# A change to a kernel

A Trainium2 kernel in raw Bass. Each change is traced through the code before it is run; then its result is given, and at the end why.

## The inputs

The reference program's inputs, by name, type and shape:

~~~text
L0_attn_x: float32 [4, 1024, 256]
L0_attn_W_theta: float32 [64, 256]
L0_attn_W_phi: float32 [64, 256]
L0_attn_W_g: float32 [256, 256]
L0_ffn_ln1_w: float32 [256]
L0_ffn_ln2_w: float32 [256]
L0_ffn_wqkv: float32 [384, 256]
L0_ffn_wo: float32 [256, 256]
L0_ffn_gate_w: float32 [8, 256]
L0_ffn_w13: float32 [8, 1024, 256]
L0_ffn_w2: float32 [8, 256, 512]
~~~

## The kernel

This version passes the check below. Parts that the changes do not touch are left out, as marked.

~~~python
from collections import deque
from contextlib import ExitStack
import numpy as np
import concourse.bass as bass
from concourse import mybir
F32 = mybir.dt.float32
BF16 = mybir.dt.bfloat16
I32 = mybir.dt.int32
U32 = mybir.dt.uint32
ALU = mybir.AluOpType
ACT = mybir.ActivationFunctionType
AX = mybir.AxisListType
P = 128
NBATCH, SEQ, D = 4, 1024, 256
KD = D // P
TPB = SEQ // P
NTILE = NBATCH * TPB
LATENT = 64
NH, NKV, HD = 16, 4, 16
GRP = NH // NKV
QK = (NH + NKV) * HD
QKV = (NH + 2 * NKV) * HD
NE, TOPK, FFN = 8, 2, 512
KF = FFN // P
EPS = 1e-5
CH = 512
QR = SEQ // CH
TPR = CH // P
THETA = 10000.0
HK = NKV * HD // 2
KPARTS = (3, 2, 1)
STACK = sum(KPARTS) * HD
NMAX = 2
NPACK = 1 + GRP
MASKED = -1e38
NSTACK = 3
GROUPS = ((0,), (1,), (2,), (3,))
RW = D + 2
NOWHERE = 1 << 20
PAD_BLOCKS = 4
NBLK, NYOUT, NLABEL = 4, 3, 8
NSLOT, NGATED = 4, 4
LAST = len(GROUPS) - 1
def split_rows():
    blocks, left = [], [0]
    for gi, g in enumerate(GROUPS):
        n = left[-1] + TOPK * len(g) * SEQ
        blocks.append((n + NE * (P - 1)) // P if gi == LAST else -(-(n - NE * (P - 1)) // P))
        left.append(n - blocks[-1] * P)
    return blocks, left[:-1]
NB, LEFT = split_rows()
NLEFT = max(LEFT) // P
assert all(n in (0, NLEFT * P) for n in LEFT)
MOST = 16
assert all(LEFT[gi] + len(g) * SEQ <= MOST * P for gi, g in enumerate(GROUPS))
WORK = [(gi, c) for gi in range(len(GROUPS)) for c in range(NB[gi])]
STAGED = sum(NB[:2])
HEAD_GROUPS = [(b, g) for b in range(NBATCH) for g in range(NKV)]
def max_units(r):
    if r:
        return [(jj, hh, 1, CH, (jj + 1) * P) for jj in range(TPR) for hh in range(GRP)]
    units = []
    for jj in range(TPR):
        w = (jj + 1) * P
        nh = GRP if jj < 2 else 2
        units += [(jj, h0, nh, w if jj < 2 else CH, w) for h0 in range(0, GRP, nh)]
    return units
def max_banks(r, u):
    return 1 if not r and max_units(r)[u][0] == 0 else 2
def heads_in(r, kt):
    n = min(GRP, CH // (CH - max(kt * P - r * CH, 0)))
    return n, range(0, GRP, n)
KEYS = ((0, 1, 2, 3), (4, 0, 5, 1, 6, 2, 7, 3))
def all_scored(b, g, r, kt):
    return ("score", b, g, r, kt, heads_in(r, kt)[1][-1])
RSQRT_STEPS = 11
NORM1_STEPS, NORM2_STEPS, NORM3_STEPS = RSQRT_STEPS + 2, RSQRT_STEPS + 3, RSQRT_STEPS + 1
HALF = TPB // 2
def gram_steps(b):
    return KD if b else TPB
PROJECT_DUE = ((-900, -800), (-2, 24), (8, 36), (20, 48))
def route_steps(gi):
    return 14, 3 + 1 + 3 + 2 * (gi > 0) + 4 + (2 if gi == LAST else 13) + 6 + (0 if not gi else 8 if gi == LAST else 14), 3
def scatter_steps(gi):
    return new_rows(gi) + [("scatter", gi, TOPK, c) for c in range(NLEFT * (gi > 0))]
def new_rows(gi):
    return [("scatter", gi, s, c) for s in range(TOPK) for c in range(len(GROUPS[gi]) * TPB)]
LATENCY, COLD, FIRST_ROWS = 0.05, 0.1, 4.0
DRAIN = {"PE": 0.15, "DVE": 0.08, "ACT": 0.11, "POOL": 0.04, "SP": 0.1}
LANDING = {"load_x": 7.0, "x1_store": 5.0, "x1_load": 6.0, "split_store": 3.2, "stack": 3.5, "maxT": 2.0, "pack": 3.0, "recip_store": 3.5, "spread": 8.0, "base_store": 4.0,
           "fill": 6.0, "carry": 7.0, "w13": 8.0, "w2": 8.0, "scatter": 4.5, "fetch": 5.0, "down": 3.5}
WORK_OF = {
    "weights": (("SP", 8.5),), "pair": (("PE", 1.9), ("ACT", 0.5)), "prepare": (("DVE", 2.0),),
    "load_x": (("SP", 1.0),), "stats": (("DVE", 0.33),), "aggr": (("DVE", 0.07),), "norm1": (("DVE", 0.08),), "xn": (("ACT", 0.49),),
    "xnT": (("PE", 0.44), ("ACT", 0.49)), "square": (("PE", 1.8), ("ACT", 0.49)), "x1": (("PE", 1.77), ("DVE", 0.61)),
# ... lines 96 to 108 left out
        took = ("PE", 0.865 * TPB / gram_steps(at[0]))
# ... lines 110 to 116 left out
        columns = CH + w if r else nh * w
# ... lines 118 to 130 left out
ENGINES = ("PE", "DVE", "ACT", "POOL", "SP")
RING = 7
IN_RING = ("pair", "xnT", "gram", "square", "x1", "hT", "v", "k_mm", "q1_mm", "q2_mm", "max", "maxT", "score", "wo", "h2T", "gate", "rank",
           "blockT", "up", "gatedT", "down")
WARM, WINDOW, WARM_TOOK, WARM_FROM = 0.8, 3.4, 0.22, 5.0
SPACING = 3.5
AHEAD = {"DVE": 1.7, "ACT": 1.9}
def plan():
    orders, steps, place = {e: [] for e in ENGINES}, [], {}
    done, count = {}, {}
    clock = dict.fromkeys(ENGINES, 0.0)
    pending = {e: {} for e in ENGINES}
# ... lines 143 to 145 left out
    NEVER = 1e9
    worked = deque()
    def chunk(b, g, r):
        return (b * NKV + g) * QR + r
    def chunk_at(m):
        return m // QR // NKV, m // QR % NKV, m % QR
    pvs = [("pv", b, g, r, kt) for b, g in HEAD_GROUPS for r in range(QR) for kt in KEYS[r]]
    pv_at = {step: m for m, step in enumerate(pvs)}
    def through(b, g):
        return [all_scored(b, g, QR - 1, last_kt[-1]), ("max", b, g, QR - 1, len(max_units(QR - 1)) - 1)]
    def gated_free(w):
        if w < STAGED:
            return [("gatedT", w - 2)] if w > 1 else []
        return [("down", w - NGATED)] if w - NGATED >= STAGED else [("gatedT", STAGED - 2)]
    def in_order(step):
        stage, b, i = step
        first = HALF // 2 if stage == "hT" else HALF
        return [(stage, b, i - 1)] if i == first else []
    def needs(step):
# ... lines 165 to 188 left out
        if stage == "gram":
            return [("xn", b, TPB - 1 if b else at[1])] + [("x1", b - 1, TPB // 2 - 1)] * (b > 0 and not at[1])
        if stage == "square":
            return [("square", b, 0), ("pair",)] if at[1] else [("gram", b, gram_steps(b) - 1)]
# ... lines 193 to 204 left out
        if stage == "v":
            return [("hT", b, TPB // 2 - 1), ("prepare",)]
        if stage in ("k_mm", "q1_mm", "q2_mm"):
            earlier = [("split", b, at[1] - 1, 2, 0)] if at[1] else [("split", b - 1, QR - 1, 2, 0)] if b else []
            return [("hT", b, 2 * at[1] + 1), ("prepare",)] + earlier + [("split", b, at[1], 0, 0)] * (stage == "q2_mm")
        if stage == "split":
            c, u, i = at[1:]
            m = (b * QR + c) * 3 + u - 2
            freed = []
            if m >= 0:
                other = (m // 3 // QR, m // 3 % QR, m % 3)
                freed = {0: [("split", *other, 2)], 1: [("split_store", *other)], 2: [("split", *other, 4)]}.get(i, [])
            return ([("split", b, c, u, i - 1)] if i else [("q2_mm", b, c) if u else ("k_mm", b, c)]) + freed
        if stage == "split_store":
# ... lines 219 to 234 left out
        if stage == "pv":
            scored = ("mask", *at) if at[3] >= at[2] * TPR else all_scored(*at)
            m = chunk(*at[:3])
            before = [pvs[pv_at[step] - 1]] if at[3] == KEYS[at[2]][0] and m else []
            packed = [("pack", *chunk_at(m - 2))] if at[3] == last_kt[at[2]] and m > 1 else []
            return [scored, ("v", b)] + before + packed
        if stage == "pack":
# ... lines 242 to 248 left out
        if stage == "spread":
            m = b * KD + at[1] - 1
            return [("recip_store", *at), ("prepare",)] + [("norm", m // KD, m % KD)] * (m >= 0)
        if stage == "norm":
            return [("spread", *at)]
# ... lines 254 to 279 left out
        if stage in ("rank", "wexp"):
            return [("route", b, route_steps(b)[0] - 1)]
        if stage == "prepare":
            return [("weights",)]
        if stage == "weight":
# ... lines 285 to 292 left out
        if stage == "fill":
            i = at[0]
            return [("prepare",)] + FILLS[max(i - 2, 0):max(i - 1, 0)]
        if stage == "w13":
            i = at[0] * NE + at[1]
# ... lines 298 to 322 left out
    FILLS = [("fill", i) for i in range(-(-NB[LAST] // PAD_BLOCKS))]
    def spread_over(first, last, steps):
        for i, step in enumerate(steps):
            yield first + (last - first) * i / max(len(steps) - 1, 1), step
    KTS = sum((r + 1) * TPR for r in range(QR))
    WHOLE = NKV * KTS
    def project(b):
# ... lines 330 to 334 left out
        steps += [(2, ("gram", b, i)) for i in range(gram_steps(b))] + [(2, ("square", b, i)) for i in range(2)]
        steps += [(3, ("xnT", b, c)) for c in range(TPB // 2)] + [(4, ("prepare",))] * (b == 0)
        for i in range(TPB // 2):
            steps += [(3, ("x1", b, i)), (5, ("stats2", b, 2 * i)), (5, ("stats2", b, 2 * i + 1))]
# ... lines 339 to 344 left out
    def close(b):
        steps = [("xhat", b, j) for j in range(TPB)]
        for j in range(TPB):
            steps += [("wo", b, j), ("square_sum", b, j)]
        steps += [("norm3", b, i) for i in range(NORM3_STEPS)]
        for c in range(TPB // 2):
            steps += [("h2", b, 2 * c), ("h2", b, 2 * c + 1), ("h2T", b, c), ("gate", b, c)]
        return steps
    def route(gi):
        hot = route_steps(gi)[0]
        return [("route", gi, i) for i in range(hot)] + [("wexp", gi), ("rank", gi)] + [("route", gi, i) for i in range(hot, sum(route_steps(gi)))]
    def sent(gi):
        steps = []
        for step in scatter_steps(gi):
            steps += [("weight", gi, step[2])] * (step[3] == 0 and step[2] < TOPK) + [step]
        return steps
    def scores():
        for n, (b, g) in enumerate(HEAD_GROUPS):
            at = n * KTS
            for r in range(QR):
                for kt in KEYS[r]:
                    for hh in heads_in(r, kt)[1]:
                        yield at, ("score", b, g, r, kt, hh)
                    at += 1
    def masks():
        for b, g in HEAD_GROUPS:
            for r in range(QR):
                for kt in [kt for kt in KEYS[r] if kt >= r * TPR]:
                    yield pv_at["pv", b, g, r, kt], ("mask", b, g, r, kt)
    def maxima():
        for n, (b, g) in enumerate(HEAD_GROUPS):
            steps = [s for r in range(QR) for s in [("max", b, g, r, u) for u in range(len(max_units(r)))] + [("maxT", b, g, r)]]
            first = len(max_units(0)) + 1 if n == 0 else 0
            yield from spread_over(-KTS, -KTS + 2, steps[:first])
            yield from spread_over((n - 1) * KTS + KTS * (n == 0), (n - 1) * KTS + 10, steps[first:])
    def stacks():
        for n, (b, g) in enumerate(HEAD_GROUPS):
            yield from spread_over((n - 1) * KTS - 6, (n - 1) * KTS, [("stack", b, g, c, qp) for c in range(QR) for qp in range(len(KPARTS))])
    def experts():
        n, steps = len(WORK), [("blockT", 0)]
        for w in range(n + 1):
            steps += [("up", w, 0)] * (w < n) + [("gatedT", w - 1)] * (0 < w <= STAGED) + [("blockT", w + 1)] * (w + 1 < n)
            steps += [("up", w, 1)] * (w < n) + [("down", w - 1)] * (w > 0)
        return [(LATER + i, s) for i, s in enumerate(steps)]
    LATER = 1e5
    END = NBATCH * WHOLE
    streams = [(iter([(-1000.0, ("weights",))]), False), (iter([(-1000.0, ("pair",))]), False), (scores(), False), (((pv_at[s] + 1, s) for s in pvs), False), (masks(), False), (maxima(), False),
               (stacks(), False), (((pv_at["pv", *chunk_at(m), last_kt[m % QR]] + 2, ("pack", *chunk_at(m))) for m in range(NBATCH * NKV * QR)), False),
               (spread_over(24, END - 50, FILLS), True),
               (iter([((b + 1.0) * WHOLE, ("base_store", b, j)) for b in range(NBATCH) for j in range(TPB)]), False),
               (iter([((b + 0.4) * WHOLE, ("x1_load", b)) for b in range(NBATCH)]), False),
               (spread_over(60, 92, [("w13", k, x) for k in range(KD) for x in range(NE)]), True), (spread_over(92, 108, [("w2", x) for x in range(NE)]), True),
               (iter([(LATER, ("fold", k, x)) for k in range(KD) for x in range(NE)]), False),
               (iter([(-1.0, ("carry", gi)) for gi in range(1, len(GROUPS))]), False), (iter([(0.0, ("ids", g[0])) for g in GROUPS[1:]]), False),
# ... lines 399 to 404 left out
        at = (g[-1] + 1) * WHOLE
        streams += [(spread_over(at + 12, at + 60, route(gi)), False), (iter([(LATER + 100 * (gi == LAST) if step[0] == "scatter" else at + 30, step) for step in sent(gi)]), False)]
    for b in range(NBATCH):
        first, last = PROJECT_DUE[b]
        steps_of = list(spread_over(first, last, project(b)))
        for n in range(11):
            streams.append((iter([(due, step) for due, (of, step) in steps_of if of == n]), False))
        streams.append((iter([(last, ("x1_store", b))]), False))
        for i in range(5):
            streams.append((spread_over(last - 8, last + 4, [("split", b, c, u, i) for c in range(QR) for u in range(3)]), False))
        streams.append((spread_over(last - 6, last + 6, [("split_store", b, c, u) for c in range(QR) for u in range(3)]), False))
        at = (b + 1) * WHOLE
        streams.append((spread_over(at, at + 12, close(b)), False))
        streams.append((spread_over(at, at + 8, [("base", b, j) for j in range(TPB)]), False))
    per_batch = {"load_x": 1, "x1_store": 1, "x1_load": 1, "stats": TPB, "aggr": TPB, "norm1": 2 * NORM1_STEPS, "xn": TPB, "xnT": TPB // 2, "gram": 0, "square": 2, "x1": TPB // 2,
                 "stats2": TPB, "aggr2": TPB, "norm2": 2 * NORM2_STEPS, "h": TPB, "hT": TPB // 2, "v": 1, "k_mm": QR, "q1_mm": QR, "q2_mm": QR,
                 "split": 15 * QR, "split_store": 3 * QR, "xhat": TPB, "wo": TPB, "base": TPB, "square_sum": TPB, "norm3": NORM3_STEPS, "h2": TPB,
                 "h2T": TPB // 2, "gate": TPB // 2}
    streams, lazy = [s for s, _ in streams], [late for _, late in streams]
    def seat(step):
        n = max_banks(*step[3:]) if step[0] == "max" else KD if step[:2] == ("gram", 0) else 1
        at = min(range(RING - n + 1), key=lambda i: max(empty[i:i + n]))
        return at, n
    def ready_at(step):
        ready = 0.0
        for s in needs(step):
            if s not in done:
                return None
            ready = max(ready, done[s] + LATENCY)
        return ready
    def keep_warm(until):
        while True:
            at = clock["PE"]
            while worked and worked[0][1] < until - WINDOW:
                worked.popleft()
            busy = sum(b - max(a, until - WINDOW) for a, b in worked)
            if at < WARM_FROM or busy > WARM * WINDOW or at + WARM_TOOK > until - 0.1:
                return
            free = [i for i in range(RING) if empty[i] + LATENCY <= at]
            if not free:
                return
            step = ("warm", count.get("warm", 0))
            count["warm"] = step[1] + 1
            orders["PE"].append(step)
            steps.append(step)
            place[step] = free[0], 1
            clock["PE"] = at + WARM_TOOK
            worked.append((at, clock["PE"]))
    heads = [next(s, None) for s in streams]
    known = [None] * len(streams)
    progress, now, sent_at = -1000.0, 0.0, 0.0
    while any(heads) or any(q for e in ENGINES for q in pending[e].values()):
        best = None
        picks = {}
        for engine in ENGINES:
            free = max(clock[engine], now)
            for queue in pending[engine].values():
                if queue:
                    ready, due, step, i = queue[0]
                    if step[0] == "up" and step[2] and ("up", step[1], 0) not in done:
                        continue
                    start = max(clock[engine], ready)
                    key = (0, due, start) if start <= free + 0.05 else (1, start, due)
                    if engine not in picks or key < picks[engine][0]:
                        picks[engine] = key, start, None, due, step, i
        for n, head in enumerate(heads):
            if head is None:
                continue
            due, step = head
            if lazy[n] and due > progress:
                continue
            if known[n] is None:
                if step[0] == "gram" and count.get("gram", 0) < sum(gram_steps(b) for b in range(step[1])) or (
                        len(step) > 1 and count.get(step[0], 0) < per_batch.get(step[0], 0) * step[1]):
                    continue
                known[n] = ready_at(step)
                if known[n] is None:
                    continue
            chain = work_of(step)
            engine = chain[0][0]
            start = max(known[n], clock[engine])
            if step[0] in IN_RING and not (step[0] == "gram" and step[2]):
                at, k = seat(step)
                start = max([start] + [empty[i] + LATENCY for i in range(at, at + k)])
                if start >= NEVER:
                    continue
            if step[0] == "scatter" and step[1] != LAST:
                start = max(start, sent_at + SPACING)
            free = max(clock[engine], now)
            if engine == "PE" and len(chain) > 1:
                other = chain[1][0]
                start = max(start, max(clock[other], now) + backlog[other] - AHEAD[other])
            key = (0, due, start) if start <= free + 0.05 else (1, start, due)
            if engine not in picks or key < picks[engine][0]:
                picks[engine] = key, start, n, due, step, 0
        for engine, pick in picks.items():
            if best is None or pick[1] < best[1][1]:
                best = engine, pick
        engine, (_, start, n, due, step, i) = best
# ... lines 504 to 510 left out
        clock[engine] = end
        if step[0] == "scatter" or step[0] == "down" and engine == "POOL":
            sent_at = start
        orders[engine].append(step)
        in_ring = step[0] in IN_RING
        if i == 0:
            steps.append(step)
            count[step[0]] = count.get(step[0], 0) + 1
            heads[n], known[n] = next(streams[n], None), None
            if in_ring and not (step[0] == "gram" and step[2]):
                place[step] = seat(step)
                for k in range(place[step][0], sum(place[step])):
                    empty[k] = NEVER
            if step[0] == "score":
                progress = due if step != through(NBATCH - 1, NKV - 1)[0] else NEVER
        else:
            pending[engine][step[0]].pop(0)
# ... lines 528 to 535 left out
        else:
            done[step] = end + DRAIN[engine] + (FIRST_ROWS if step == ("load_x", 0) else LANDING.get(step[0], 0.0))
        if in_ring and engine in ("DVE", "ACT") and all(e not in ("DVE", "ACT") for e, _ in chain[i + 1:]):
            for s in [("gram", step[1], 0)] if step[0] == "gram" else [step, ("q1_mm", *step[1:])] if step[0] == "q2_mm" else [step]:
                for k in range(place[s][0], sum(place[s])):
                    empty[k] = end + DRAIN[engine]
    assert not any(heads)
    return orders, steps, place
class Queue:
    def __init__(self, engine, sem):
        self.engine, self.sem, self.passed = engine, sem, {}
    def wait_ge(self, name, n):
        if n > self.passed.get(name, 0):
            self.passed[name] = n
            self.engine.wait_ge(self.sem[name], n)
def slot(name, depth, m, parts=1):
    return f"{name}{m % depth}", 16 * parts * (m // depth + 1)
def mega_kernel(nc, x, wtheta, wphi, wgT, ln1, ln2, wqkvT, woT, gateT, w13T, w2T,
                rope_q, rope_k, eye, tri, ids, out):
    with ExitStack() as ctx:
        orders, steps, place = plan()
        nth, last = {}, {}
        for step in steps:
            last[step[0]] = nth[step] = last.get(step[0], 0) + 1
        def sb(name, shape, dt=F32):
            return ctx.enter_context(nc.sbuf_tensor(name, shape, dt))[:]
        def carve(mem, sizes):
            at, views = 0, []
            for n in sizes:
                views.append(mem[:, at:at + n])
                at += n
            assert at <= mem.shape[1], (at, mem.shape)
            return views
        def grid(view, a):
            return view.rearrange("p (a b) -> p a b", a=a)
        w13_mem = sb("w13_mem", [P, KD * NE * 2 * FFN])
        w2_mem = sb("w2_mem", [P, NE * KF * D])
        (*sets, gram_f, gw_f, mix_f, cosT, sinT, rot1, rot2, qk32_0, qres_0, split_f, cosK) = carve(
            w13_mem, [TPB * D, TPB * D, KD * SEQ, KD * SEQ, KD * D, KD * D, KD * D, SEQ, SEQ, CH, CH, CH, CH, 2 * 3 * CH // 2, SEQ])
        xn, xnT = [grid(v, TPB) for v in sets[0:2]], [grid(v, KD) for v in sets[2:4]]
        h, hT = xn, xnT
        gram, gw, mix = grid(gram_f, KD), grid(gw_f, KD), grid(mix_f, KD)
        splits = [s.rearrange("p (s q) -> p s q", s=3) for s in (
            split_f.bitcast(BF16)[:, 0:3 * CH], split_f.bitcast(BF16)[:, 3 * CH:6 * CH])]
# ... lines 580 to 583 left out
        cosK, sinK = cosK[0:2 * HK], cosK[2 * HK:4 * HK]
        wgT_s, pairT, wqkv_s = grid(wgT_f, KD), grid(pair_f, KD), grid(wqkv_f, KD)
        x1 = [grid(x_even, TPB), grid(x_odd, TPB)]
        x1_late = sb("x1_late", [P, TPB * D]).rearrange("p (t c) -> p t c", t=TPB)
        v1 = sb("v1", [P, NBATCH * TPB * NKV * (HD + 1)]).rearrange("p (b t g c) -> p b t g c", b=NBATCH, t=TPB, g=NKV)
# ... lines 589 to 599 left out
        sums = sb("sums", [P, 2 * GRP * SEQ // P])
# ... lines 601 to 603 left out
        ln2_s = sb("ln2_s", [P, KD])
        ident = sb("ident", [P, P])
        identb = sb("identb", [P, P], BF16)
        causal = sb("causal", [P, P], BF16)
        before = sb("before", [P, P], BF16)
        onesb = sb("onesb", [P, P], BF16)
# ... lines 610 to 634 left out
        blocks = [sb(f"block{i}", [P, RW]) for i in range(NBLK)]
        blockT = [grid(sb(f"blockT{i}", [P, KD * P]), KD) for i in range(2)]
        gated = [sb(f"gated{i}", [P, FFN]) for i in range(2)]
        gatedT = [sb(f"gatedT{i}", [P, FFN]) for i in range(2)]
        def gated_of(w):
            return gated[w % 2] if w < STAGED else (gated + gatedT)[w % NGATED]
        youts = [sb(f"yout{i}", [P, D]) for i in range(NYOUT)]
        slots = [grid(m[:, i * KD * 2 * FFN:(i + 1) * KD * 2 * FFN], KD) for m in (probs_mem, stack_mem) for i in range(2)]
        assert len(slots) == NSLOT
        labels = sb("labels", [P, NLABEL * 2])
# ... lines 645 to 650 left out
        def hot(gi):
            return routing[gi][4].bitcast(BF16)[:, 0:len(GROUPS[gi]) * TPB * NE]
        def places(gi):
            nt = len(GROUPS[gi]) * TPB
            wk, wts = routing[gi][6], routing[gi][5]
            return (wk[:, 0:nt], wk[:, nt:2 * nt], routing[gi][9][:, 0:NLEFT]), (wts[:, 0:nt], wts[:, nt:2 * nt])
        psum = ctx.enter_context(nc.psum_tensor("psum", [P, 8 * CH], F32))[:]
        bank = [psum[:, i * CH:(i + 1) * CH] for i in range(8)]
        pv_bank = bank[7]
        assert all(len(g) == 1 for g in GROUPS)
        emptied = {
# ... lines 662 to 667 left out
            "up": lambda s: ("gated", nth[s]), "gatedT": lambda s: ("gatedT_out", nth[s]), "down": lambda s: ("y", nth[s])}
        turn, free = {}, {}
        for step in steps:
            if step in place:
                at, n = place[step]
                turn[step] = psum[:, at * CH:(at + n) * CH], [free[i] for i in range(at, at + n) if i in free]
                if step[0] != "warm":
                    for i in range(at, at + n):
                        free[i] = emptied[step[0]](step)
        def gram_parts(b):
            return grid(turn["gram", b, 0][0], KD)[:, :, 0:D]
        recips = nc.dram_tensor("recips", [NBATCH * KD, 2 * QR, GRP, CH], F32, kind="Internal").ap()
        parts = [nc.dram_tensor(f"qk_parts{b}", [3, QR, QK, CH], BF16, kind="Internal").ap() for b in range(NBATCH)]
        rows = [nc.dram_tensor(f"routed{i}", [n * P + (LEFT + [0])[i + 1], RW], F32, kind="Internal").ap() for i, n in enumerate(NB)]
# ... lines 682 to 685 left out
        def kview(w):
            return w.rearrange("(k p) n -> p k n", p=P)
        def q_rows(b, qp, c):
            return parts[b][qp, c, 0:NH * HD, :].rearrange("(i g h) t -> g i (h t)", g=NKV, h=GRP)
        names = ["load_eye", "load_latent", "load_wg", "load_wqkv", "load_rope", "load_tri", "load_ids", "load_ln2", "load_wo", "load_gate",
                 "x_half0", "x_half1", "x1_store", "x1_load", "set", "ids", "carry_load", *[f"stack{i}_{c}" for i in range(NSTACK) for c in range(QR)],
                 "pair_mm", "xnT_mm", "gram_mm", "square_mm", "x1_mm", "hT_mm", "v_mm", "k_mm", "q1_mm", "q2_mm", "max_mm", "maxT_mm",
                 "score_mm", "pv_mm", "wo_mm", "h2T_mm", "gate_mm", "rank_mm", "blockT_mm", "up_mm", "gatedT_mm", "down_mm",
                 "pair_out", "xnT_out", "gram_out", "square_out", "hT_out", "v_out", "split_hi", "split_mid", "exp", "pv_out", "h2T_out",
                 "weight_exp", "tanh", "gatedT_out", "stage_even", "stage_odd", "xhat", "w13", "gate_w", "square_sum",
                 "const", "wqkv", "stats", "aggr", "norm1", "xn", "x1", "stats2", "aggr2", "norm2", "h", "rope", "split_sum", "split_res", "split_lo",
                 "max", "neg", "recip", "norm", "x2", "norm3", "h2", "logits", "route", "rank_out", "weight",
                 "blockT_out", "gated", "y", "label", "mask", "base", "add_out"]
# ... lines 699 to 701 left out
        sem = {n: ctx.enter_context(nc.semaphore(n)) for n in names}
        def buffer_loaded(q, b, g, r):
            n = b * NKV + g
            for c in range(r + 1):
                q.wait_ge(f"stack{n % NSTACK}_{c}", 16 * 2 * len(KPARTS) * (n // NSTACK + 1))
        def stack_read(q, b, g):
            q.wait_ge("score_mm", nth[all_scored(b, g, QR - 1, KEYS[-1][-1])])
            q.wait_ge("max_mm", nth["max", b, g, QR - 1, len(max_units(QR - 1)) - 1])
        def attention_done(q):
            q.wait_ge("pv_mm", last["pv"])
            stack_read(q, *HEAD_GROUPS[-1])
        def landed(q, name, depth, n):
            for m in range(max(n - depth, 0), n):
                q.wait_ge(*slot(name, depth, m))
        def split_unit(b, c, u):
            return (b * QR + c) * 3 + u
        def chunk(b, g, r):
            return (b * NKV + g) * QR + r
        def scatters(gi):
            return sum(len(scatter_steps(i)) for i in range(gi + 1))
        def rows_sent(gi):
            return scatters(gi - 1) + len(new_rows(gi))
        def routed(gi, part):
            n = sum(sum(route_steps(i)) for i in range(gi))
            first, second, third = route_steps(gi)
            return n + {"hot": first, "places": first + second, "all": first + second + third}[part]
        block = ctx.enter_context(nc.Block())
        @block.sync
        def _(e):
            q = Queue(e, sem)
            def load_x(b):
                for i in range(2):
                    half = slice(i * TPB // 2, (i + 1) * TPB // 2)
                    q.wait_ge(f"x_half{i}", 16 * b)
                    if b > 1:
                        q.wait_ge("x1_store", 32 * (b - 1))
                        q.wait_ge("h", TPB * (b - 1))
                    e.dma_start(x1[b % 2][:, half], x_v[b][:, half]).then_inc(sem[f"x_half{i}"], 16)
            load_x(0)
            e.dma_start(ident, eye).then_inc(sem["load_eye"], 16)
            e.dma_start(wt_f, wtheta).then_inc(sem["load_latent"], 16)
            e.dma_start(wp_f, wphi).then_inc(sem["load_latent"], 16)
            e.dma_start(wgT_s, kview(wgT)).then_inc(sem["load_wg"], 16)
            e.dma_start(wqkv_s, kview(wqkvT)).then_inc(sem["load_wqkv"], 16)
            e.dma_start(ln1_s, ln1.rearrange("(k p) -> p k", p=P), allow_slow_non_contiguous=True).then_inc(sem["load_wqkv"], 16)
            for dst, src in ((cosT, rope_q[0]), (sinT, rope_q[1]), (cosK, rope_k[0]), (sinK, rope_k[1])):
                e.dma_start(dst, src).then_inc(sem["load_rope"], 16)
            e.dma_start(tri_in.rearrange("p (a b) -> p a b", a=2), tri).then_inc(sem["load_tri"], 16)
            e.dma_start(ids_s, ids).then_inc(sem["load_ids"], 16)
            e.dma_start(ln2_s, ln2.rearrange("(k p) -> p k", p=P), allow_slow_non_contiguous=True).then_inc(sem["load_ln2"], 16)
            e.dma_start(wo_s, kview(woT)).then_inc(sem["load_wo"], 16)
            e.dma_start(gate_s, kview(gateT)).then_inc(sem["load_gate"], 16)
            def projected():
                q.wait_ge("square_mm", last["square"])
                q.wait_ge("v_mm", last["v"])
                q.wait_ge("q2_mm", last["q2_mm"])
                q.wait_ge("split_lo", last["k_mm"] * 3)
                q.wait_ge("rope", 7 * last["k_mm"])
                landed(q, "split_store", 4, last["k_mm"] * 3)
                q.wait_ge("x1_store", 32 * NBATCH)
            for step in orders["SP"]:
                stage, *at = step
                if stage == "load_x" and at[0]:
                    load_x(at[0])
                elif stage == "x1_store":
                    b, = at
                    q.wait_ge("x1", TPB // 2 * (b + 1))
                    for i in range(2):
                        half = slice(i * TPB // 2, (i + 1) * TPB // 2)
                        e.dma_start(out_v[b][:, half], x1[b % 2][:, half]).then_inc(sem["x1_store"], 16)
                elif stage == "x1_load":
# ... lines 773 to 775 left out
                    for i in range(2):
                        half = slice(i * TPB // 2, (i + 1) * TPB // 2)
                        e.dma_start(x1_late[:, half], out_v[b][:, half]).then_inc(sem["x1_load"], 16)
                elif stage == "split_store":
# ... lines 780 to 786 left out
                elif stage == "stack":
# ... lines 788 to 794 left out
                    e.dma_start(s[to:to + nk * HD, c, 0:GRP, :].rearrange("p h t -> p (h t)"),
                                q_rows(b, qp, c)[g].unsqueeze(1).broadcast_to([HD, nk, GRP * CH])).then_inc(landing, 16)
                elif stage == "maxT":
                    b, g, r = at
# ... lines 799 to 823 left out
                elif stage == "spread":
                    b, k = at
                    m = b * KD + k
                    q.wait_ge(*slot("recips_store", 2, m))
                    q.wait_ge("const", 4)
                    q.wait_ge("norm", m)
                    q.wait_ge(*slot("spread", 2, m - 2, 2 * QR))
                    for gi in range(2):
                        for r in range(QR):
                            e.dma_start(recip_rows[gi * GRP * HD:(gi + 1) * GRP * HD, r * CH:(r + 1) * CH],
                                        recips[m][gi * QR + r].unsqueeze(1).broadcast_to([GRP, HD, CH])).then_inc(sem[f"spread{m % 2}"], 16)
                elif stage == "base_store":
                    b, j = at
# ... lines 837 to 840 left out
                elif stage == "fill":
# ... lines 842 to 845 left out
                    q.wait_ge("set", 2)
                    e.dma_start(to, pad.unsqueeze(1).broadcast_to([P, to.shape[1], RW])).then_inc(sem[f"pad_store{m % 2}"], 16)
                elif stage == "carry":
                    gi, = at
# ... lines 850 to 877 left out
        def _(e):
            q = Queue(e, sem)
            made = 0
            def setting():
                nonlocal made
                q.wait_ge("set", made)
                made += 1
# ... lines 885 to 896 left out
            setting()
            e.iota(iota, pattern=[[1, 32]], base=0, channel_multiplier=0, allow_small_or_imprecise_dtypes=True).then_inc(sem["set"], 1)
            setting()
            e.iota(iota128, pattern=[[P, MOST + 1]], base=0, channel_multiplier=0, allow_small_or_imprecise_dtypes=True).then_inc(sem["set"], 1)
            setting()
            e.memset(onesf, 1.0).then_inc(sem["set"], 1)
            setting()
            e.iota(iota_left, pattern=[[P, NLEFT]], base=0, channel_multiplier=1, allow_small_or_imprecise_dtypes=True).then_inc(sem["set"], 1)
            setting()
            e.iota(falling, pattern=[[-1, NE]], base=NE, channel_multiplier=0, allow_small_or_imprecise_dtypes=True).then_inc(sem["set"], 1)
            setting()
            e.memset(resets, 1.0).then_inc(sem["set"], 1)
# ... lines 909 to 982 left out
        def _(e):
            q = Queue(e, sem)
            for step in orders["ACT"]:
                stage, *at = step
                if stage == "pair":
                    q.wait_ge("pair_mm", 1)
                    e.activation(pairT, grid(turn[step][0], KD), ACT.Copy, scale=float(D) ** -0.5).then_inc(sem["pair_out"], 1)
                elif stage == "xn":
                    b, j = at
# ... lines 992 to 1030 left out
                elif stage == "xnT":
                    b, c = at
                    q.wait_ge("xnT_mm", nth[step])
                    if b > 1:
                        q.wait_ge("v_mm", b - 1)
                        q.wait_ge("q2_mm", QR * (b - 1))
                    e.activation(xnT[b % 2][:, :, 2 * c * P:(2 * c + 2) * P], grid(turn[step][0], KD), ACT.Copy).then_inc(sem["xnT_out"], 1)
                elif stage == "gram" and at[1] == gram_steps(at[0]) - 1:
                    q.wait_ge("gram_mm", nth[step])
                    e.activation(gram, gram_parts(at[0]), ACT.Copy).then_inc(sem["gram_out"], 1)
                elif stage == "square":
                    q.wait_ge("square_mm", nth[step])
                    e.activation((gw, mix)[at[1]], grid(turn[step][0], KD), ACT.Copy).then_inc(sem["square_out"], 1)
                elif stage == "hT":
                    b, c = at
                    q.wait_ge("hT_mm", nth[step])
                    q.wait_ge("x1_mm", TPB // 2 * (b + 1))
                    e.activation(hT[b % 2][:, :, 2 * c * P:(2 * c + 2) * P], grid(turn[step][0], KD), ACT.Copy).then_inc(sem["hT_out"], 1)
                elif stage == "v":
                    b, = at
# ... lines 1051 to 1064 left out
                elif stage == "score":
# ... lines 1066 to 1068 left out
                    q.wait_ge("pv_mm", m - 1)
                    e.activation(probs[m % 2][:, hh:hh + n, q0:CH], grid(turn[step][0][:, 0:n * (CH - q0)], n), ACT.Exp, scale=float(HD) ** -0.5).then_inc(sem["exp"], 1)
                elif stage == "pv":
                    b, g, r, kt = at
# ... lines 1073 to 1077 left out
                elif stage == "h2T":
                    q.wait_ge("h2T_mm", nth[step])
                    q.wait_ge("gate_mm", nth[step] - 1)
                    e.activation(h2T, grid(turn[step][0], KD), ACT.Copy).then_inc(sem["h2T_out"], 1)
                elif stage == "wexp":
                    gi, = at
# ... lines 1084 to 1112 left out
        def _(e):
            q = Queue(e, sem)
            made = {}
            def in_chain(name):
                q.wait_ge(name, made.get(name, 0))
                made[name] = made.get(name, 0) + 1
            def rsqrt(name, dst, a, u, w):
# ... lines 1120 to 1136 left out
            def norm1(b):
                q.wait_ge("xn", TPB * (b - 1))
                for half in range(2):
                    s, m = (v[:, b % 2][:, :, half * HALF:(half + 1) * HALF] for v in (rt, mv.rearrange("p s t c -> p s c t")))
                    q.wait_ge("aggr", TPB * b + HALF * (half + 1))
                    in_chain("norm1")
                    e.tensor_scalar(s[:, 1], m[:, 1], EPS, None, ALU.add).then_inc(sem["norm1"], 1)
                    yield
                    yield from rsqrt("norm1", s[:, 0], s[:, 1], s[:, 2], s[:, 3])
                    in_chain("norm1")
                    e.scalar_tensor_tensor(s[:, 4], m[:, 0], -1.0, s[:, 0], ALU.mult, ALU.mult).then_inc(sem["norm1"], 1)
                    yield
# ... lines 1149 to 1165 left out
            def norm3(b):
                q.wait_ge("square_sum", TPB * (b + 1))
                q.wait_ge("h2", TPB * b)
                t = rt[:, 2]
                in_chain("norm3")
                e.tensor_scalar(t[:, 1], sumsq, 1.0 / D, EPS, ALU.mult, ALU.add).then_inc(sem["norm3"], 1)
                yield
                yield from rsqrt("norm3", rstd2, t[:, 1], t[:, 2], t[:, 3])
            def route(gi):
# ... lines 1175 to 1186 left out
                def by_expert(v):
                    return v.unsqueeze(1).broadcast_to([P, nt, NE])
                def by_row(v):
                    return v.unsqueeze(2).broadcast_to([P, nt, NE])
                d, w2c = wk[:, 0:nt], wk[:, nt:2 * nt]
                for ev, lv, qv, at in ((e1v, l1, q1, lg), (e2v, l2, q2, runv)):
# ... lines 1193 to 1254 left out
                in_chain(n)
                e.tensor_tensor(jmv, cnt.unsqueeze(2).broadcast_to([P, NE, MOST]), bounds.unsqueeze(1).broadcast_to([P, NE, MOST]), beyond
                                ).then_inc(sem[n], 1)
                yield
# ... lines 1259 to 1333 left out
                if gi:
                    def of_left(v):
                        return v.unsqueeze(1).broadcast_to([P, NLEFT, NE])
                    m1, m2, m3 = (grid(v[:, 0:NLEFT * NE], NLEFT) for v in (e1, e2, tot))
                    rows_i = iota_left.unsqueeze(2).broadcast_to([P, NLEFT, NE])
                    in_chain(n)
                    e.tensor_tensor(m1, rows_i, of_left(old_first), ALU.is_ge).then_inc(sem[n], 1)
# ... lines 1341 to 1381 left out
                    yield
                acc, ended = blk[0:1, 0:nb], grid(route_mem[0:1, 0:nb * (NE - 1)], nb)
                in_chain(n)
                e.tensor_tensor(ended, iota[0:1, 0:nb].unsqueeze(2).broadcast_to([1, nb, NE - 1]), endb[0:1, 0:NE - 1].unsqueeze(1).broadcast_to([1, nb, NE - 1]), ALU.is_ge
                                ).then_inc(sem[n], 1)
                yield
# ... lines 1388 to 1394 left out
            def go_on(make, *key):
                if (make, key) not in chains:
                    chains[make, key] = make(*key)
                next(chains[make, key])
            for step in orders["DVE"]:
                stage, *at = step
                if stage == "prepare":
                    q.wait_ge("load_eye", 16)
                    e.tensor_copy(identb, ident).then_inc(sem["const"], 1)
                    q.wait_ge("load_tri", 16)
                    e.tensor_scalar(causal, tri_in[:, 0:P], MASKED, None, ALU.mult).then_inc(sem["const"], 1)
                    e.tensor_copy(before, tri_in[:, P:2 * P]).then_inc(sem["const"], 1)
                    e.memset(onesb, 1.0).then_inc(sem["const"], 1)
                    e.memset(pv_bank, 0.0).then_inc(sem["const"], 1)
                    q.wait_ge("load_wqkv", 32)
                    for k in range(KD):
# ... lines 1411 to 1427 left out
                elif stage == "x1":
# ... lines 1429 to 1431 left out
                    q.wait_ge("xn", TPB * (b + 1))
                    e.tensor_tensor(to, grid(turn[step][0], 2), to, ALU.add).then_inc(sem["x1"], 1)
                elif stage == "stats2":
                    b, j = at
# ... lines 1436 to 1445 left out
                elif stage == "k_mm":
                    b, c = at
                    cols, n, bk = slice(c * CH, (c + 1) * CH), split_unit(b, c, 0), turn[step][0]
                    lo, hi = slice(0, HK), slice(HK, 2 * HK)
                    q.wait_ge("k_mm", nth[step])
                    q.wait_ge("load_rope", 64)
# ... lines 1452 to 1455 left out
                elif stage == "q2_mm":
                    b, c = at
                    cols, n = slice(c * CH, (c + 1) * CH), split_unit(b, c, 0)
                    first, second = turn["q1_mm", b, c][0], turn[step][0]
                    q.wait_ge("q1_mm", nth[step])
# ... lines 1461 to 1466 left out
                    e.tensor_tensor(rot2, first, sinT[:, cols], ALU.mult).then_inc(sem["rope"], 1)
                elif stage == "split" and at[0] == 0 and at[3] in (0, 4):
                    b, c, u, i = at
                    m, n = split_unit(b, c, u), (2 * HK, P, P)[u]
# ... lines 1471 to 1479 left out
                elif stage == "max":
# ... lines 1481 to 1483 left out
                    took = turn[step][0]
                    took = took[:, 0:CH + w].unsqueeze(1) if r else took[:, 0:nh * pitch].rearrange("p (h k) -> p h k", h=nh)[:, :, 0:w]
                    q.wait_ge("max_mm", nth[step])
                    q.wait_ge("maxT_mm", chunk(b, g, r) - 1)
# ... lines 1488 to 1511 left out
                elif stage == "gate":
                    b, c = at
                    q.wait_ge("gate_mm", nth[step])
                    if b > 1:
                        q.wait_ge("route", routed(b - 2, "hot"))
                    e.tensor_copy(logits[:, b % 2 * TPB + 2 * c:b % 2 * TPB + 2 * c + 2], grid(turn[step][0][:, 0:2 * NE], 2)).then_inc(sem["logits"], 1)
                elif stage == "route":
                    go_on(route, at[0])
# ... lines 1520 to 1530 left out
                    if s:
                        landed(q, "scatter", 6, nth["scatter", gi, 0, nt - 1])
                    e.tensor_copy(hrow[:, :, D + 1], places(gi)[1][s]).then_inc(sem["weight"], 1)
                elif stage == "blockT":
                    w, = at
                    q.wait_ge("blockT_mm", w + 1)
                    q.wait_ge("up_mm", 2 * (w - 1))
                    e.tensor_copy(blockT[w % 2], grid(turn[step][0][:, 0:KD * P], KD)).then_inc(sem["blockT_out"], 1)
                elif stage == "up":
                    w, half = at
                    if half == 0:
                        q.wait_ge("tanh", w + 1)
                        q.wait_ge("up_mm", nth[step])
                        e.scalar_tensor_tensor(gated_of(w), gated_of(w), 1.0, turn[step][0], ALU.add, ALU.mult).then_inc(sem["gated"], 1)
                    else:
                        q.wait_ge("up_mm", nth[step])
                        q.wait_ge("gated", 2 * w + 1)
                        e.tensor_tensor(gated_of(w), turn[step][0], gated_of(w), ALU.mult).then_inc(sem["gated"], 1)
                elif stage == "down":
                    w, = at
                    q.wait_ge("down_mm", w + 1)
                    q.wait_ge("add_out", 16 * (w - NYOUT + 1))
                    q.wait_ge("label", w + 1)
                    e.tensor_scalar(youts[w % NYOUT], turn[step][0][:, 0:D], labels[w % NLABEL][:, 1:2], None, ALU.mult).then_inc(sem["y"], 1)
                elif stage == "stage_odd":
                    w, = at
                    gi, c = WORK[w]
                    q.wait_ge("w13", KD * NE)
                    q.wait_ge("route", routed(gi, "all"))
                    attention_done(q)
                    if w - NSLOT >= STAGED:
                        q.wait_ge("up_mm", 2 * (w - NSLOT + 1))
                    at_w = e.value_load(bexp[gi][0:1, c:c + 1], min_val=0, max_val=(NE - 1) * 2 * FFN)
                    e.tensor_copy(slots[w % NSLOT][:, 1], w13_s[:, 1, bass.ds(at_w, 2 * FFN)]).then_inc(sem["stage_odd"], 1)
        @block.tensor
        def _(e):
            q = Queue(e, sem)
            offset = {}
            for step in orders["PE"]:
                stage, *at = step
                if step in turn:
                    bk, emptied_at = turn[step]
                    for signal in emptied_at:
                        q.wait_ge(*signal)
                if stage == "warm":
                    q.wait_ge("load_eye", 16)
                    e.matmul(bk[:, 0:P], ident, ident, start=True, stop=True)
                elif stage == "pair":
                    q.wait_ge("load_latent", 32)
                    for k in range(KD):
                        m = e.matmul(bk[:, k * D:(k + 1) * D], wp_f[:, k * P:(k + 1) * P], wt_f, start=True, stop=True)
                    m.then_inc(sem["pair_mm"], 1)
                elif stage == "xnT":
                    b, c = at
                    q.wait_ge("load_eye", 16)
                    q.wait_ge("xn", nth["xn", b, 2 * c + 1])
                    for i in range(4):
                        j, k = 2 * c + i % 2, i // 2
                        m = e.transpose(bk[:, i * P:(i + 1) * P], xn[b % 2][:, j, k * P:(k + 1) * P], ident)
                    m.then_inc(sem["xnT_mm"], 1)
                elif stage == "gram":
                    b, i = at
                    to = gram_parts(b)
                    q.wait_ge("xn", TPB * (b + 1) if b else i + 1)
                    for j, k in [(j, i) for j in range(TPB)] if b else [(i, k) for k in range(KD)]:
                        m = e.matmul(to[:, k], xn[b % 2][:, j, k * P:(k + 1) * P], xn[b % 2][:, j], start=(j == 0), stop=(j == TPB - 1))
                    m.then_inc(sem["gram_mm"], 1)
                elif stage == "square":
                    b, second = at
                    lhs, rhs = (pairT, gw) if second else (gram, wgT_s)
                    if second:
                        q.wait_ge("square_out", nth[step] - 1)
                        q.wait_ge("pair_out", 1)
                    else:
                        q.wait_ge("gram_out", b + 1)
                        q.wait_ge("load_wg", 16)
                    for r in range(KD):
                        for k in range(KD):
                            m = e.matmul(bk[:, r * D:(r + 1) * D], lhs[:, k, r * P:(r + 1) * P], rhs[:, k], start=(k == 0), stop=(k == KD - 1))
                    m.then_inc(sem["square_mm"], 1)
                elif stage == "x1":
                    b, i = at
                    q.wait_ge("square_out", KD * (b + 1))
                    q.wait_ge("xnT_out", TPB // 2 * (b + 1))
                    for c in range(2):
                        j = 2 * i + c
                        for k in range(KD):
                            m = e.matmul(bk[:, c * D:(c + 1) * D], xnT[b % 2][:, k, j * P:(j + 1) * P], mix[:, k], start=(k == 0), stop=(k == KD - 1))
                    m.then_inc(sem["x1_mm"], 1)
                elif stage == "hT":
                    b, c = at
                    q.wait_ge("h", nth["h", b, 2 * c + 1])
                    for i in range(4):
                        j, k = 2 * c + i % 2, i // 2
                        m = e.transpose(bk[:, i * P:(i + 1) * P], h[b % 2][:, j, k * P:(k + 1) * P], ident)
                    m.then_inc(sem["hT_mm"], 1)
                elif stage == "v":
# ... lines 1628 to 1643 left out
                elif stage == "max":
# ... lines 1645 to 1647 left out
                    buffer_loaded(q, b, g, r)
                    q.wait_ge("const", 4)
                    if w == P and not r:
                        e.matmul(grid(bk, GRP), identb, causal.unsqueeze(1).broadcast_to([P, GRP, P]), start=True, stop=False)
                    for c in range(nh):
                        rows_of = s[0:STACK, r, h0 + c, jj * P:(jj + 1) * P]
                        if r:
                            e.matmul(bk[:, 0:CH], rows_of, s[0:STACK, 0, GRP, :], start=True, stop=True)
                        to = bk[:, CH:CH + w] if r else bk[:, c * pitch:c * pitch + w]
                        if w == P and not r:
                            m = e.matmul(to, rows_of, s[0:STACK, r, GRP, 0:w], start=False, stop=c == nh - 1)
                        else:
                            e.matmul(to, rows_of, s[0:STACK, r, GRP, 0:w], start=True, stop=False)
                            m = e.matmul(to[:, w - P:w], identb, causal, start=False, stop=True)
                    m.then_inc(sem["max_mm"], 1)
                elif stage == "maxT":
                    b, g, r = at
                    q.wait_ge("max", nth["max", b, g, r, len(max_units(r)) - 1])
                    e.transpose(bk[0:16, 0:P], mx[:, r], ident).then_inc(sem["maxT_mm"], 1)
                elif stage == "score":
                    b, g, r, kt, hh = at
# ... lines 1669 to 1671 left out
                    for i in range(n):
                        m = e.matmul(bk[:, i * (CH - q0):(i + 1) * (CH - q0)], s[0:STACK + NMAX, kt // TPR, GRP, kt % TPR * P:(kt % TPR + 1) * P],
                                     s[0:STACK + NMAX, r, hh + i, q0:CH], start=True, stop=True)
                    m.then_inc(sem["score_mm"], 1)
                elif stage == "pv":
# ... lines 1677 to 1681 left out
                    q.wait_ge("v_out", b + 1)
                    q.wait_ge("const", 5)
                    if kt == KEYS[r][0]:
                        q.wait_ge("pv_out", chunk(b, g, r))
# ... lines 1686 to 1695 left out
                elif stage == "h2T":
                    b, c = at
                    q.wait_ge("h2", nth["h2", b, 2 * c + 1])
                    for i in range(4):
                        t, k = i % 2, i // 2
                        m = e.transpose(bk[:, i * P:(i + 1) * P], hrow[:, 2 * c + t, k * P:(k + 1) * P], ident)
                    m.then_inc(sem["h2T_mm"], 1)
                elif stage == "gate":
# ... lines 1704 to 1710 left out
                elif stage == "rank":
                    gi, = at
                    n8 = len(GROUPS[gi]) * TPB * NE
                    q.wait_ge("route", routed(gi, "hot"))
                    q.wait_ge("const", 4)
                    e.matmul(bk[:, 0:n8], before, hot(gi), start=True, stop=True)
                    e.matmul(bk[:, n8:2 * n8], onesb, hot(gi), start=True, stop=True).then_inc(sem["rank_mm"], 1)
                elif stage == "blockT":
                    w, = at
                    q.wait_ge(*slot("block_load", 6, w))
                    for k in range(KD):
                        m = e.transpose(bk[:, k * P:(k + 1) * P], blocks[w % NBLK][:, k * P:(k + 1) * P], ident)
                    m.then_inc(sem["blockT_mm"], 1)
                elif stage == "up":
# ... lines 1725 to 1743 left out
                elif stage == "gatedT":
                    w, = at
                    q.wait_ge("gated", 2 * (w + 1))
                    for k in range(KF):
                        m = e.transpose(bk[:, k * P:(k + 1) * P], gated[w % 2][:, k * P:(k + 1) * P], ident)
                    m.then_inc(sem["gatedT_mm"], 1)
                elif stage == "down":
# ... lines 1751 to 1759 left out
def rope_tables():
    inv_freq = (np.float32(1.0) / np.power(np.float32(THETA), np.arange(0, HD, 2, dtype=np.float32) / np.float32(HD))).astype(np.float32)
    freqs = (np.arange(SEQ, dtype=np.float32)[:, None] * inv_freq[None, :]).T
    cos, sin = np.cos(freqs), np.sin(freqs)
    q = np.stack([np.repeat(a, NH, axis=0) for a in (cos, sin)])
    k = np.stack([np.repeat(np.concatenate(a), NKV, axis=0) for a in ((cos, cos), (-sin, sin))])
    return np.ascontiguousarray(q), np.ascontiguousarray(k)
def kernel(L0_attn_x, L0_attn_W_theta, L0_attn_W_phi, L0_attn_W_g, L0_ffn_ln1_w, L0_ffn_ln2_w,
# ... lines 1768 to 1770 left out
    def lay(a):
        return np.ascontiguousarray(np.asarray(a))
# ... lines 1773 to 1787 left out
    args = [nc.dram_tensor(k, v.shape, mybir.dt.from_np(v.dtype), kind="ExternalInput").ap() for k, v in ins.items()]
    out = nc.dram_tensor("out_0", [NBATCH, SEQ, D], F32, kind="ExternalOutput").ap()
# ... lines 1790 to 1793 left out
~~~

## The check

Each version is built for the chip and then run in the instruction-level simulator with its race detector on. The run must end, and the outputs must be finite and agree with the reference within bounds. A version can fail by a data race, a semaphore race, a deadlock, NaN or inf, wrong values, a read of memory that it has not written, or a refusal by the build. The simulator fills memory that was never written with NaN and refuses most reads of bytes that still belong to an earlier tile.

## Change 1, to the kernel above

~~~diff
--- before.py
+++ after.py
@@ -447,7 +447,8 @@
             count["warm"] = step[1] + 1
             orders["PE"].append(step)
             steps.append(step)
-            place[step] = free[0], 1
+            pairs = [i for i in free if i + 1 in free] if done.get(("prepare",), NEVER) < at else []
+            place[step] = (pairs[0], 2) if pairs else (free[0], 1)
             clock["PE"] = at + WARM_TOOK
             worked.append((at, clock["PE"]))
     heads = [next(s, None) for s in streams]
@@ -1573,8 +1574,14 @@
                     for signal in emptied_at:
                         q.wait_ge(*signal)
                 if stage == "warm":
-                    q.wait_ge("load_eye", 16)
-                    e.matmul(bk[:, 0:P], ident, ident, start=True, stop=True)
+                    if place[step][1] == 2:
+                        q.wait_ge("const", 4)
+                        for i in range(2):
+                            rows_of = slice(i * P // 2, (i + 1) * P // 2)
+                            e.matmul(grid(bk[:, i * CH:i * CH + 2 * P], 2), identb[rows_of], causal[rows_of].unsqueeze(1).broadcast_to([P // 2, 2, P]), start=True, stop=True)
+                    else:
+                        q.wait_ge("load_eye", 16)
+                        e.matmul(bk[:, 0:P], ident, ident, start=True, stop=True)
                 elif stage == "pair":
                     q.wait_ge("load_latent", 32)
                     for k in range(KD):
~~~

### Trace

1. The diff, hunk by hunk.
 - Hunk 1, `keep_warm` in `plan()`: a warm step may take two adjacent ring banks (`place[step] = (pairs[0], 2)`) once `done[("prepare",)] < at`; otherwise one bank as before. Touches `place`, and through it `turn` and its wait list.
 - Hunk 2, tensor queue, stage `warm`: for a two-bank place, wait `const >= 4`, then two matmuls, K = 64 each, stationary `identb[rows_of]`, moving `causal[rows_of]` broadcast to [64, 2, 128], outputs `bk[:, 0:256]` and `bk[:, 512:768]`. The one-bank branch is unchanged.

2. Names and values in hunk 1. `done` is a dict of step to float; `done.get(("prepare",), NEVER) < at` is False before prepare is planned, since NEVER = 1e9. `NEVER` is assigned in `plan` before `keep_warm` runs. `done` for prepare is written on the ordinary path, because `("prepare",)` is a head step and others need it through `needs`. `free` holds indices in 0..6, so a pair i, i+1 lies in 0..6 and never reaches bank 7, `pv_bank`. First pair 0,1; a middle one 3,4; last 5,6: columns 2560 to 3583, inside the 4096 of `psum`.

3. Does the warm step leave the planner's ring state stale? `empty` is not altered for a warm step, before or after the edit. Its cost stays `WARM_TOOK`. The planner's clock shapes the plan; the real ordering comes from semaphores. The remaining question is whether each bank the warm writes has been emptied by its reader in the kernel.

4. Waits for the two banks. In the turn loop, `at, n = place[step]`, `turn[step] = psum[:, at * CH:(at + n) * CH], [free[i] for i in range(at, at + n) if i in free]`. With n = 2 the list holds both banks' signals, and the tensor queue waits for each in `for signal in emptied_at`. For place (3, 2) this is `free[3]` and `free[4]`. The step does not write `free`, as `if step[0] != "warm"` says, so the next owner waits on the same signal of the earlier reader. That owner is on TensorE too.

5. Could a wait on the second bank be one that never comes, a deadlock? `free[4]` belongs to the last step in `steps` order that held bank 4. `keep_warm` demands `empty[i] + LATENCY <= at` for both members; `empty` is NEVER while a holder is unfinished, so each holder's evacuation is already planned on its engine. At that moment the holder's reader is already appended to `orders`, before any later step that could depend on this warm. Everything planned earlier depends only on earlier planned steps, so the order stays acyclic. The same test already protects the single bank. For gram, several steps share one place and only `("gram", b, 0)` is in `place`, released at the ACT end of the last one. `("q1_mm")` is released with q2_mm. The `emptied` lines are partly left out, but `free` semantics per bank do not depend on who asks.

6. Is `const >= 4` right for the operands? In prepare: `tensor_copy(identb, ident)` is const 1, `tensor_scalar(causal, ...)` is 2, `before` 3, `onesb` 4, `pv_bank` memset 5. All five are increments from VectorE, issued in order. The threshold 4 covers `identb` and `causal`, and the existing `max` stage reads the same two under the same wait. Both are written once, in prepare, in the printed lines; they are `sb` tensors of their own, not carved from `w13_mem`, so the later w13 load does not overwrite them.
 Would waiting on const 4 hang? It is satisfied by prepare, which waits on `load_eye` and `load_tri`, both issued by SP before its order loop. Prepare needs `("weights",)` only. Since `done[prepare] < at`, prepare is already in the plan's past, and nothing it needs can lie behind this warm.

7. Wait cache in `Queue.wait_ge`: `passed["const"]` becomes 4 possibly earlier than before. Later `const` waits of 4 are skipped, correctly since the value is monotone; pv's wait of 5 is still emitted. `load_eye` is not waited in the pair branch, but it reads `identb`, not `ident`; later branches that read `ident` emit their own wait if needed. Closed.

8. Shapes and operand legality. `identb[rows_of]` for i = 0 is [64, 128] bf16, K = 64, M = 128. `causal[rows_of]` is [64, 128], `.unsqueeze(1)` [64, 1, 128], broadcast [64, 2, 128]: 256 moving columns, below 512. `grid(bk[:, i * CH:i * CH + 2 * P], 2)` is [128, 2, 128] over 256 fp32 columns, 1 KiB, inside one 2 KiB bank; for i = 1 it starts at column 512 of a 1024-column `bk`. Precedence: `i * P // 2` is 0 then 64, `(i + 1) * P // 2` is 64 then 128. Both operands share a start partition, 0 then 64. The max stage uses the same broadcast form with a count of 4.
 The dtypes match, bf16 with bf16, and the output is fp32.

9. Row tiles. K = 64 at partitions 0..63 and 64..127 puts the two matmuls on different row tiles, which the Trainium skill says may run concurrently, and it says that two TensorE writes from different row tiles into one bank × quadrant raise `PSUM_COLLISION`. Do the two share a bank? The first writes bank `at`, the second `at + 1`: disjoint. So within the step there is no collision.

10. What about the neighbours on the queue? The i = 1 matmul (row tile 64) into bank at+1 may be followed by another warm. Suppose the next warm is again a pair at the same place: its i = 0 matmul (rows 0..63) goes to bank `at`, while the preceding i = 1 goes to `at + 1`; but the next i = 1, rows 64..127, goes to `at + 1` as before, same row tile. The first-to-third are also the same row tile and bank. If the next pair sits at `at + 1` (say (3,2) then (4,2)), its i = 0, rows 0..63, writes bank 4 just after i = 1, rows 64..127, wrote bank 4. Can that happen back to back? `free` is computed at `clock["PE"]`, and `pairs[0]` is the lowest pair; no real step between two warms of one `keep_warm` call takes a bank, and `empty` only gets further past with time, so the lowest pair can only fall: (4,2) then (3,2) if bank 3 becomes free. Then: i = 0, rows 0..63, writes 4; i = 1, rows 64..127, writes 5; next i = 0 writes 3; next i = 1, rows 64..127, writes 4. The earlier writer of bank 4 is rows 0..63, two matmuls back with different rows, and nothing but queue order stands between them.

11. Do other stages meet this? After a warm pair at (0,2), a real step seats in the bank with smallest `empty`, which may be `at + 1`. Its K is 128 for most stages, using all four row groups, hence overlapping rows 64..127 of the previous matmul; a tile sharing row groups cannot stream concurrently with it. The K = 128 case therefore follows in the array. Score and max use K of STACK = 96 or 98: row groups 0..2 or 0..3, both overlapping group 2 (rows 64..95) of the i = 1 matmul. Against the earlier K = 128 matmul, the i = 0 and i = 1 matmuls also overlap rows. So among the stages listed here the half-height pairs are disjoint from one another, and step 10's shift produces same-bank contact. There an i = 1 matmul of rows 64..127 (to bank 5) and an i = 0 of rows 0..63 (to bank 3) lie between; the i = 1 matmul into bank 4 must queue behind the intervening i = 1 on the same rows, which started after the bank 4 writer, of equal 256 column length. The Trainium skill gives matmuls as starting and completing in program order, with only about 4 ns between starts of distinct row tiles, so the second i = 1 starts about when the first pair's streams end. Contact is marginal at most and needs bank 3 to fall free between two warms.

12. Values and NaN. `causal` is a finite -1e38 multiple of 0 or 1; `identb` half is 0 or 1. Products are at most 1e38 in magnitude, below fp32's limit, with one nonzero term. Each matmul is `start=True`, and nobody reads the result: the next owner's first matmul in a bank carries start or is a transpose, and printed stages open this way. Could `start=True` clear an open accumulation group? Both banks are free by `empty`, so no group is open in them; `gram` keeps its banks at NEVER from its first step on. Bank 7, where pv accumulates, is not reachable.

13. Replanning: `place` does not feed costs, so `orders` is unchanged by the edit, and only the warm's extra real time and waits differ. The SBUF size does not change.

14. Weighing. No certain fault was found. The riskiest new access is the write of `bk[:, 512:768]` into the second bank, closed by `[free[i] for i in range(at, at + n) if i in free]`, with the row tile pair kept apart by the `i * CH` offset. The residue is the narrow shift of step 10. The forecast is a pass, with a data race on a PSUM bank as the runner-up.

Verdict before the run: it passes the check (chance of passing: 82 in 100).

### Result

The version failed with a data race.

~~~text
PsumBankConflict: PSUM bank conflict (core 0): PE WRITE(psum) and the earlier PE WRITE(psum) both use PSUM bank 1, partitions 0-31, and nothing orders them: the earlier instruction is PE instruction #92 and engine PE is only synchronized with PE instructions through #83. PSUM collision: two Tensor Engine matmuls from different row tiles (stationary operands at SBUF partitions 0 and 64, tiling mode 64x128) write the same PSUM bank quadrant (partitions 0-127 and 0-127) without ordering. The PE array runs different row tiles of one tiling mode concurrently; on trn2 this is NRT error 1004 (PSUM_COLLISION) at 4 or more fp32 columns per matmul and silently wrong sums at 1-2 columns.
Prior Instruction I-9990 :  PE Matmult out=[dt.float32@psum_set+512:[[4096, 128], [1, 256]]] in=[dt.bfloat16@causal_set:[[128, 64], [0, 2], [1, 128]], dt.bfloat16@identb_set:[[128, 64], [1, 128]]] start_tensor_calc=True stop_tensor_calc=True tile_size=(64, 128) tile_position=(0, 0) 
Current Instruction I-9994 :  PE Matmult out=[dt.float32@psum_set+512:[[4096, 128], [1, 256]]] in=[dt.bfloat16@causal_set+8192:[[128, 64], [0, 2], [1, 128]], dt.bfloat16@identb_set+8192:[[128, 64], [1, 128]]] start_tensor_calc=True stop_tensor_calc=True tile_size=(64, 128) tile_position=(64, 0) 
~~~

## Trying a fix

Step 10 found this downward shift: I-9990 is the i = 0 matmul of a pair at (1, 2), I-9994 the i = 1 matmul of one at (0, 2). Both write bank 1, from partitions 0 and 64. Each bank needs one fixed row half.

~~~diff
--- before.py
+++ after.py
@@ -1578,5 +1578,6 @@
                         q.wait_ge("const", 4)
                         for i in range(2):
-                            rows_of = slice(i * P // 2, (i + 1) * P // 2)
+                            half = (place[step][0] + i) % 2
+                            rows_of = slice(half * P // 2, (half + 1) * P // 2)
                             e.matmul(grid(bk[:, i * CH:i * CH + 2 * P], 2), identb[rows_of], causal[rows_of].unsqueeze(1).broadcast_to([P // 2, 2, P]), start=True, stop=True)
                     else:
~~~

Bank parity now fixes the row half: even banks take rows 0 to 63, odd banks rows 64 to 127. Two half-height warm matmuls on one bank therefore share a row tile, however pairs shift. Places, waits and operands stay the same, and the two halves of a pair still differ. The remaining risk is another half-height matmul, or a second fault hidden behind the first. Chance of passing: 90 in 100.

The patched version passed the check.

The pass confirms that tying the row half to bank parity clears the race; the patched version was not run on a chip. It cures the fault without a wait and keeps every pair seat. The printed code shows no second place to mend. In the forecast, "Places, waits and operands stay the same" is false for operands: a pair seated at an odd bank now swaps its two row halves.

## Why change 1 failed

The deciding rule stands on the PSUM page of the Trainium skill: different row tiles may not access one bank at the same time, and software must order them. Queue order is not enough.

Before the change, each warm matmul read all 128 rows of `ident`, so no two warms used different row tiles. A warm leaves no signal in `free`, so no wait list names an earlier warm.

The hazard is the chip's; whether these two matmuls overlap there was not run.

The trace in hindsight. Step 11 went wrong. It dismissed the case that step 10 had built as "Contact is marginal at most and needs bank 3 to fall free between two warms". It took program-order start and completion, plus an estimate of stream lengths, for the software ordering that the rule cited in step 9 demands. The printed loop already showed that no wait counts an earlier warm: `if step[0] != "warm"` skips the `free` update. It also treated the shift as rare, although `free = [i for i in range(RING) if empty[i] + LATENCY <= at]` is recomputed for each warm.

Step 10 also calls the earlier writer "two matmuls back"; it is three back, with two between. Step 14 wrongly calls the write into the second bank closed: its `i * CH` offset separates banks only inside one pair. Steps 4 and 5 are right about earlier readers, but the wait list that step 14 relies on names no earlier warm.

To carry over. When a change makes matmuls use fewer than 128 rows at different start partitions, list for each PSUM bank and 32-partition quadrant which row tiles of one tiling mode write it across successive steps. Where they differ, require a semaphore wait, an explicit drain or a fixed tile-to-bank mapping rather than queue order.
